# A change to a kernel

A Trainium2 kernel in Tile for eight cores. Each change is traced through the code before it is run; then its result is given, and at the end why.

## The inputs

From the reference program:

~~~python
kernel_name = 'mk_prb_d1_jaxref_r8_3ebd5c'
~~~

The reference program's inputs, by name, type and shape, before any split over the cores:

~~~text
L0_attn_hidden_states: bfloat16 [16, 512, 128]
L0_attn_Wq: bfloat16 [128, 128]
L0_attn_bq: bfloat16 [128]
L0_attn_Wk: bfloat16 [128, 128]
L0_attn_bk: bfloat16 [128]
L0_attn_Wv: bfloat16 [128, 128]
L0_attn_bv: bfloat16 [128]
L0_attn_Wo: bfloat16 [128, 128]
L0_attn_bo: bfloat16 [128]
L0_attn_rel_k: bfloat16 [41, 8]
L0_attn_rel_v: bfloat16 [41, 8]
L0_ffn_g1: bfloat16 [128]
L0_ffn_g2: bfloat16 [128]
L0_ffn_Wq: bfloat16 [128, 128]
L0_ffn_Wkc: bfloat16 [32, 128]
L0_ffn_Wvc: bfloat16 [32, 128]
L0_ffn_Wo: bfloat16 [128, 128]
L0_ffn_Wr: bfloat16 [8, 128]
L0_ffn_expert_bias: bfloat16 [8]
L0_ffn_sW1: bfloat16 [128, 128]
L0_ffn_sW2: bfloat16 [128, 128]
L0_ffn_sW3: bfloat16 [128, 128]
L0_ffn_eW1: bfloat16 [8, 128, 128]
L0_ffn_eW2: bfloat16 [8, 128, 128]
L0_ffn_eW3: bfloat16 [8, 128, 128]
~~~

## The kernel

This version passes the check below.

~~~python
import numpy as np
import ml_dtypes
import concourse.tile as tile
import concourse.bass as bass
from concourse import mybir
F32 = mybir.dt.float32
F32R = mybir.dt.float32r
BF = mybir.dt.bfloat16
AF = mybir.ActivationFunctionType
OP = mybir.AluOpType
AX = mybir.AxisListType
BIG = 1e30
def input_shard_spec():
    return {"L0_attn_hidden_states": (("core_a", "core_b", "hbm"), None, None)}
def _consts():
    c = {}
    c["ident"] = np.eye(128)
    sel = np.zeros((128, 16, 32)); mr0 = np.zeros((128, 16, 32))
    for o in range(128):
        sel[o, o // 8, o % 8] = 1
        mr0[o, o // 8, 8:24] = 1
    c["sel"] = sel.reshape(128, 512); c["mr0"] = mr0.reshape(128, 512)
    ind = np.zeros((4, 32, 512)); mq = np.zeros((4, 32, 512))
    kk = np.arange(512)
    mq[:, :8] = 1 / np.sqrt(8.0)
    for i in range(16):
        ind[:, 8 + i] = kk < 32 * i - 19
        mq[:, 8 + i] = (kk // 32 == i) / np.sqrt(8.0)
    ind[:, 24] = 1
    c["ind"] = ind.reshape(128, 512); c["mq"] = mq.reshape(128, 512)
    ohk = np.zeros((128, 70))
    for x in range(70):
        ohk[np.clip(x - 50, -20, 20) + 20, x] += 1
        ohk[40, x] -= 1
    c["ohk"] = ohk
    ohv = np.zeros((128, 512))
    for m in range(275):
        ohv[np.clip(m - 127, -20, 20) + 20, m] += 1
        ohv[40, m] -= 1
    for m in range(148):
        ohv[np.clip(m - 147, -20, 20) + 20, 275 + m] += 1
        ohv[0, 275 + m] -= 1
    c["ohv"] = ohv
    mbd = np.zeros((4, 4, 8, 32)); seli = np.zeros((4, 4, 8, 4, 32))
    for j in range(4):
        mbd[:, j, :, 3 - j::4] = 1
    for i in range(4):
        for d in range(8):
            seli[i, :, d, i, d] = 1
    c["mbd"] = mbd.reshape(128, 32); c["seli"] = seli.reshape(128, 128)
    return c
def kernel(tc, ins, outs):
    nc = tc.nc
    V, A, G, T = nc.vector, nc.scalar, nc.gpsimd, nc.tensor
    def full(t):
        return t[tuple(slice(None) for _ in t.shape)]
    A_ = lambda n: full(ins["L0_attn_" + n])
    F_ = lambda n: full(ins["L0_ffn_" + n])
    x = A_("hidden_states")
    cs = _consts()
    names = ["ident", "sel", "mr0", "ind", "ohk", "ohv", "mbd", "seli"]
    offs, w = {}, 0
    for n in names:
        offs[n] = (w, cs[n].shape[1]); w += cs[n].shape[1]
    cb_d = nc.inline_tensor(np.concatenate([cs[n] for n in names], 1).astype(ml_dtypes.bfloat16), name="cb")
    cf_d = nc.inline_tensor(np.concatenate([cs["ident"], cs["mq"]], 1).astype(np.float32), name="cf")
    rows_d = nc.inline_tensor(np.concatenate([np.full((1, 1024), -198.0), np.ones((1, 4096))], 1).astype(ml_dtypes.bfloat16), name="rows")
    from contextlib import ExitStack
    RT32 = float(np.sqrt(32.0))
    with ExitStack() as es:
        P1 = es.enter_context(tc.sbuf_pool(name="p1", bufs=1))
        PA = es.enter_context(tc.sbuf_pool(name="pa", bufs=2))
        DP = es.enter_context(tc.tile_pool(name="dp", bufs=1, space=bass.MemoryType.DRAM))
        cur, kept = {}, {}
        def once(pool, shape, dt, name, **k):
            if name not in kept:
                kept[name] = pool.tile(shape, dt, name=name, **k)
            return kept[name]
        def ring(shape, dt=F32, name="S"):
            return cur["ps"].tile(shape, dt, name=name, tag="S", bufs=cur["nS"])
        def misc(shape, dt=F32, name="M"):
            return cur["ps"].tile(shape, dt, name=name, tag="M", bufs=cur["nM"])
        def avb(shape, name):
            return cur["ps"].tile(shape, F32, name=name, tag="AV", bufs=1)
        def mm(out, lhsT, rhs, start, stop=True, **k):
            T.matmul(out, lhsT=lhsT, rhs=rhs, start=start, stop=stop, skip_group_check=True, **k)
        cur.update(ps=es.enter_context(tc.psum_pool(name="ps", bufs=1)), nS=2, nM=3)
        X = P1.tile([128, 8, 128], BF, name="X")
        for b in range(2):
            (nc.scalar if b else nc.sync).dma_start(out=X[:, 4 * b:4 * b + 4, :], in_=x[b].rearrange("(q p) e -> p q e", p=128))
        CF = P1.tile([128, 640], F32, name="CF")
        CB = P1.tile([128, w], BF, name="CB")
        C = {n: CB[:, offs[n][0]:offs[n][0] + offs[n][1]] for n in names}
        ID, IDF, MQ = C["ident"], CF[:, 0:128], CF[:, 128:640]
        def load(ap, shape, name, eng=nc.sync):
            t = P1.tile(shape, BF, name=name)
            eng.dma_start(out=t[:], in_=ap)
            return t
        nc.scalar.dma_start(out=CF[:], in_=cf_d[:, :])
        nc.scalar.dma_start(out=CB[:], in_=cb_d[:, :])
        fWq = load(F_("Wq"), [128, 128], "fWq")
        fWkc = load(F_("Wkc"), [32, 128], "fWkc")
        g12 = P1.tile([128, 2], BF, name="g12")
        nc.sync.dma_start(out=g12[:, 0:1], in_=F_("g1").unsqueeze(1))
        fWvc = load(F_("Wvc"), [32, 128], "fWvc")
        fWo = load(F_("Wo"), [128, 128], "fWo")
        aWq = load(A_("Wq"), [128, 128], "aWq")
        aWk = load(A_("Wk"), [128, 128], "aWk")
        aWv = load(A_("Wv"), [128, 128], "aWv")
        cols = P1.tile([128, 4], BF, name="cols")
        rk, rv = A_("rel_k"), A_("rel_v")
        rkt, rvt = rk.tensor, rv.tensor
        nc.sync.dma_start(out=cols[:, 2:3], in_=bass.AP(rkt, 0, [[0, 16], [1, 8], [1, 1]]))
        nc.sync.dma_start(out=cols[:, 3:4], in_=bass.AP(rkt, 320, [[0, 16], [1, 8], [1, 1]]))
        nc.sync.dma_start(out=cols[:, 0:1], in_=A_("bq").unsqueeze(1))
        nc.sync.dma_start(out=cols[:, 1:2], in_=A_("bk").unsqueeze(1))
        rk41 = load(rk, [41, 8], "rk41")
        rv41 = load(rv, [41, 8], "rv41")
        bvb = P1.tile([128, 128], BF, name="bvb")
        nc.sync.dma_start(out=bvb[:], in_=A_("bv").partition_broadcast(128))
        rvb = P1.tile([128, 2, 8], BF, name="rvb")
        nc.sync.dma_start(out=rvb[:], in_=bass.AP(rvt, 0, [[0, 128], [320, 2], [1, 8]]))
        aWo = load(A_("Wo"), [128, 128], "aWo")
        bob = P1.tile([128, 128], BF, name="bob")
        nc.sync.dma_start(out=bob[:], in_=A_("bo").partition_broadcast(128))
        nc.sync.dma_start(out=g12[:, 1:2], in_=F_("g2").unsqueeze(1))
        fWr = load(F_("Wr"), [8, 128], "fWr")
        ebb = P1.tile([128, 8], BF, name="ebb")
        nc.sync.dma_start(out=ebb[:], in_=F_("expert_bias").partition_broadcast(128))
        Wn = {}
        for n in ("1", "3", "2"):
            t = P1.tile([128, 9, 128], BF, name="Wn" + n)
            nc.sync.dma_start(out=t[:, 0:8, :], in_=F_("eW" + n).rearrange("e f d -> f e d"))
            nc.sync.dma_start(out=t[:, 8, :], in_=F_("sW" + n))
            Wn[n] = t
        Qs = P1.tile([97, 4, 1024], BF, name="Qs", tag="u2")
        Ks = P1.tile([97, 1024], BF, name="Ks")
        wsrc = P1.tile([128, 512], BF, name="wsrc")
        V.memset(wsrc[:], 0.0)
        nc.gpsimd.dma_start(out=Ks[96:97, :], in_=rows_d[:, 0:1024])
        nc.gpsimd.dma_start(out=Qs[96:97, :, :].rearrange("p a b -> p (a b)"), in_=rows_d[:, 1024:5120])
        def warm(n, rhs):
            pj = ring([128, 512])
            for _ in range(n):
                mm(pj[:], wsrc[:, 0:128], rhs, True)
        warm(28, wsrc[:])
        neg = P1.tile([128, 16], F32, name="neg")
        G.memset(neg[:], -0.5)
        wup = P1.tile([128, 1], F32, name="wup")
        A.activation(out=wup[:], in_=neg[:, 0:1], func=AF.Exp)
        zf = P1.tile([128, 128], F32, name="zf")
        G.memset(zf[:], 0.0)
        G.memset(zf[:, 64:96], 1.0)
        VF = P1.tile([128, 2, 8, 128], F32R, name="VF", tag="u1")
        V.tensor_copy(out=VF[:, 0], in_=zf[:].unsqueeze(1).to_broadcast([128, 8, 128]))
        for s in range(4):
            V.tensor_copy(out=VF[:, 1, :, 32 * s:32 * s + 32],
                          in_=(zf[:, 64:96] if s == 3 else zf[:, 0:32]).unsqueeze(1).to_broadcast([128, 8, 32]))
        rkrep = P1.tile([41, 4, 32], BF, name="rkrep")
        TB = P1.tile([128, 4, 70], BF, name="TB")
        rwt = [P1.tile([128, 4, 4, 101], BF, name=f"rw{i}") for i in range(2)]
        NRS = 3
        rst = [P1.tile([128, 16 * 288 + 96], BF, name=f"rs{i}") for i in range(NRS)]
        st = P1.tile([128, 8, 6], F32, name="st")
        mv = P1.tile([128, 8, 2], F32, name="mv")
        vv = P1.tile([128, 2, 2, 4], F32, name="vv")
        nmr = P1.tile([128, 8], F32, name="nmr")
        xnb = P1.tile([128, 8, 128], BF, name="xnb", tag="xnb")
        nx = P1.tile([128, 8, 128], F32, name="nx")
        g12f = P1.tile([128, 2], F32, name="g12f")
        V.tensor_copy(out=g12f[:, 0:1], in_=g12[:, 0:1])
        nh = P1.tile([128, 1024], BF, name="nh")
        nl = P1.tile([128, 1024], BF, name="nl")
        xnT = P1.tile([128, 1024], BF, name="xnT")
        for b in range(2):
            sl, cl = slice(4 * b, 4 * b + 4), slice(512 * b, 512 * b + 512)
            for t in range(4 * b, 4 * b + 4):
                V.bn_stats(out=st[:, t, :], in_=X[:, t, :])
            for t in range(4 * b, 4 * b + 4):
                V.bn_aggr(out=mv[:, t, :], in_=st[:, t, :])
            V.tensor_scalar(out=vv[:, b, 0, :], in0=mv[:, sl, 1], scalar1=1e-5, scalar2=None, op0=OP.add)
            V.tensor_scalar(out=vv[:, b, 1, :], in0=mv[:, sl, 1], scalar1=1.0 + 1e-6, scalar2=1e-11, op0=OP.mult, op1=OP.add)
            vf = vv[:, b].rearrange("p a b -> p (a b)")
            pw0 = G.tensor_tensor(out=vf, in0=vf, in1=neg[:, 0:8], op=OP.pow)
            V.scalar_tensor_tensor(out=nmr[:, sl], in0=mv[:, sl, 0], scalar=-1.0, in1=vv[:, b, 0, :], op0=OP.mult, op1=OP.mult)
            ptr = misc([128, 4, 128])
            for t in range(4):
                V.tensor_scalar(out=nx[:, 4 * b + t, :], in0=X[:, 4 * b + t, :], scalar1=mv[:, 4 * b + t, 0:1],
                                scalar2=vv[:, b, 1, t:t + 1], op0=OP.subtract, op1=OP.mult)
                T.transpose(ptr[:, t, :], nx[:, 4 * b + t, :], IDF)
            A.activation(out=nh[:, cl], in_=ptr[:].rearrange("p a b -> p (a b)"), func=AF.Identity, scale=g12f[:, 0:1])
            V.scalar_tensor_tensor(out=nl[:, cl], in0=ptr[:].rearrange("p a b -> p (a b)"), scalar=g12f[:, 0:1], in1=nh[:, cl],
                                   op0=OP.mult, op1=OP.subtract)
        ptw = misc([128, 8, 128], BF)
        T.transpose(ptw[:, 0, :], fWq[:], ID)
        T.transpose(ptw[:, 1, 0:32], fWkc[:], ID[0:32, 0:32])
        T.transpose(ptw[:, 2, 0:32], fWvc[:], ID[0:32, 0:32])
        WqTr = P1.tile([128, 4, 3, 32], BF, name="WqTr")
        WkTr = P1.tile([128, 3, 32], BF, name="WkTr")
        WvfT = P1.tile([128, 32], BF, name="WvfT")
        V.tensor_copy(out=WkTr[:], in_=ptw[:, 1, 0:32].unsqueeze(1).to_broadcast([128, 3, 32]))
        V.tensor_copy(out=WqTr[:], in_=ptw[:, 0, :].rearrange("p (h d) -> p h d", h=4).unsqueeze(2).to_broadcast([128, 4, 3, 32]))
        V.tensor_copy(out=WvfT[:], in_=ptw[:, 2, 0:32])
        def fproj(b, h):
            cl = slice(512 * b, 512 * b + 512)
            wt = WkTr[:] if h < 0 else WqTr[:, h]
            dst = Ks[:, cl] if h < 0 else Qs[:, h, cl]
            lo = 32 if h < 0 else 64
            pq = misc([96, 512])
            mm(pq[:], wt.rearrange("p a b -> p (a b)"), nh[:, cl], True, False)
            mm(pq[:], wt.rearrange("p a b -> p (a b)"), nl[:, cl], False)
            A.copy(out=dst[0:96], in_=pq[:])
            V.tensor_tensor(out=dst[lo:lo + 32], in0=pq[lo:lo + 32], in1=dst[lo:lo + 32], op=OP.subtract)
        def fvals(b):
            pv = misc([128, 4, 32])
            for t in range(4):
                cl = slice(512 * b + t * 128, 512 * b + t * 128 + 128)
                mm(pv[:, t, :], nh[:, cl], WvfT[:], t == 0, False)
                mm(pv[:, t, :], nl[:, cl], WvfT[:], False)
            V.tensor_copy(out=VF[:, 0, 4 * b:4 * b + 4, 0:32], in_=pv[:])
            V.tensor_copy(out=VF[:, 1, 4 * b:4 * b + 4, 32:64], in_=pv[:])
        for h in (-1, 0, 1):
            fproj(0, h)
        fvals(0)
        WT = {n: P1.tile([128, 9, 128], BF, name="WT" + n) for n in ("1", "3", "2")}
        WofT = P1.tile([128, 128], F32, name="WofT")
        WrT = P1.tile([128, 8], BF, name="WrT")
        WvT = P1.tile([128, 128], BF, name="WvT")
        WoT = P1.tile([128, 128], BF, name="WoT")
        SELQ = P1.tile([128, 512], BF, name="SELQ")
        D = P1.tile([128, 1], F32, name="D")
        bqk = P1.tile([128, 8], F32, name="bqk")
        WqTx = P1.tile([128, 512], BF, name="WqTx")
        WkTx = P1.tile([128, 512], BF, name="WkTx")
        Qn = P1.tile([128, 2, 4, 512], BF, name="Qn")
        Kn = P1.tile([128, 2, 4, 512], BF, name="Kn")
        MT = P1.tile([128, 128 * 8], BF, name="MT")
        MR = P1.tile([128, 160], BF, name="MR")
        ML = P1.tile([128, 160], BF, name="ML")
        Va = P1.tile([128, 16, 17, 16], BF, name="Va")
        BV = P1.tile([128, 2, 16, 8], F32, name="BV")
        xn = nx
        RS = {}
        def late_memsets():
            with tc.issue_after(pw0.ins):
                late_memsets_()
        def late_memsets_():
            G.memset(rkrep[:], 0.0)
            G.memset(TB[:], 0.0)
            for i in range(2):
                G.memset(rwt[i][:], 0.0)
            for i in range(2):
                G.memset(cpad[i][:], 0.0)
            G.memset(rst[0][:], 0.0)
            G.memset(Va[:], 0.0)
            G.memset(Va[:, :, 0:16, 8:9], 1.0)
            for i in range(1, NRS):
                G.memset(rst[i][:], 0.0)
            for t in range(8):
                G.tensor_scalar(out=xn[:, t, :], in0=X[:, t, :], scalar1=mv[:, t, 0:1], scalar2=vv[:, t // 4, 0, t % 4:t % 4 + 1],
                                op0=OP.subtract, op1=OP.mult)
        def xnt(b):
            ptb = misc([128, 4, 128], BF)
            for t in range(4 * b, 4 * b + 4):
                A.activation(out=xnb[:, t, :], in_=X[:, t, :], func=AF.Identity, scale=vv[:, b, 0, t % 4:t % 4 + 1], bias=nmr[:, t:t + 1])
                T.transpose(ptb[:, t % 4, :], xnb[:, t, :], ID)
            A.copy(out=xnT[:, 512 * b:512 * b + 512], in_=ptb[:].rearrange("p a b -> p (a b)"))
        def selw():
            cf = P1.tile([128, 2], F32, name="cf_")
            V.tensor_copy(out=cf[:], in_=cols[:, 2:4])
            V.tensor_tensor(out=D[:], in0=cf[:, 0:1], in1=cf[:, 1:2], op=OP.subtract)
            V.scalar_tensor_tensor(out=SELQ[:], in0=C["mr0"], scalar=D[:], in1=C["sel"], op0=OP.mult, op1=OP.add)
            pwk = misc([128, 512])
            mm(pwk[:], aWk[:], C["sel"], True)
            A.copy(out=WkTx[:], in_=pwk[:])
            pwq = misc([128, 512])
            mm(pwq[:], aWq[:], SELQ[:], True)
            A.copy(out=WqTx[:], in_=pwq[:])
        def selb():
            pb = misc([128, 16])
            for hg in range(4):
                mm(pb[:, hg:hg + 1], SELQ[:, hg * 128:hg * 128 + 128], cols[:, 0:1], hg == 0)
            for hg in range(4):
                mm(pb[:, 4 + hg:5 + hg], C["sel"][:, hg * 128:hg * 128 + 128], cols[:, 1:2], False, False)
                mm(pb[:, 4 + hg:5 + hg], C["sel"][:, hg * 128:hg * 128 + 128], cols[:, 3:4], False)
            V.tensor_copy(out=bqk[:], in_=pb[:, 0:8])
        def qk(b, hg, k):
            pq = misc([128, 512])
            mm(pq[:], (WkTx if k else WqTx)[:, hg * 128:hg * 128 + 128], xnT[:, b * 512:b * 512 + 512], True)
            if k:
                V.scalar_tensor_tensor(out=Kn[:, b, hg, :], in0=pq[:], scalar=bqk[:, 4 + hg:5 + hg], in1=C["ind"], op0=OP.add, op1=OP.add)
            else:
                V.scalar_tensor_tensor(out=Qn[:, b, hg, :], in0=pq[:], scalar=bqk[:, hg:hg + 1], in1=MQ, op0=OP.add, op1=OP.mult)
        def reltabs():
            V.tensor_copy(out=rkrep[:, :, 0:8], in_=rk41[:].unsqueeze(1).to_broadcast([41, 4, 8]))
            pt_ = misc([128, 70])
            mm(pt_[:], rkrep[:].rearrange("p a b -> p (a b)"), C["ohk"][0:41, :], True)
            for g in range(4):
                V.tensor_copy(out=TB[32 * g:32 * g + 32, g, :], in_=pt_[32 * g:32 * g + 32, :])
            pf_ = misc([128, 4, 8])
            for m in range(4):
                mm(pf_[:, m, :], C["ohv"][0:41, m * 128:m * 128 + 128], rv41[:], m == 0)
            ft = P1.tile([128, 4, 8], BF, name="ft")
            V.tensor_copy(out=ft[:], in_=pf_[:])
            fd = DP.tile([512, 8], BF, name="fd")
            nc.sync.dma_start(out=fd[:].rearrange("(m p) d -> p m d", p=128), in_=ft[:])
            fdt = fd[:].tensor
            nc.sync.dma_start(out=MT[:], in_=bass.AP(fdt, 0, [[8, 128], [1, 1024]]))
            nc.sync.dma_start(out=MR[:], in_=bass.AP(fdt, 128 * 8, [[8, 128], [1, 160]]))
            nc.sync.dma_start(out=ML[:], in_=bass.AP(fdt, 275 * 8, [[8, 128], [1, 160]]))
        def wts1():
            p_ = misc([128, 4, 128], BF)
            T.transpose(p_[:, 0, :], aWv[:], ID)
            T.transpose(p_[:, 1, :], fWo[:], ID)
            T.transpose(p_[:, 2, :], aWo[:], ID)
            T.transpose(p_[:, 3, 0:8], fWr[:], ID[0:8, 0:8])
            V.tensor_copy(out=WvT[:], in_=p_[:, 0, :])
            V.tensor_copy(out=WofT[:], in_=p_[:, 1, :])
            V.tensor_copy(out=WoT[:], in_=p_[:, 2, :])
            V.tensor_copy(out=WrT[:], in_=p_[:, 3, 0:8])
            for v in range(2):
                V.tensor_tensor(out=BV[:, v], in0=bvb[:].rearrange("p (h d) -> p h d", d=8),
                                in1=rvb[:, v, :].unsqueeze(1).to_broadcast([128, 16, 8]), op=OP.add)
        def vals(b):
            pvv = misc([128, 4, 128])
            for t in range(4):
                mm(pvv[:, t, :], xnT[:, (4 * b + t) * 128:(4 * b + t) * 128 + 128], WvT[:], t == 0)
            for v in range(2):
                V.tensor_tensor(out=Va[:, 8 * b + v:8 * b + 8:2, 0:16, 0:8], in0=pvv[:].rearrange("p t (h d) -> p t h d", d=8),
                                in1=BV[:, v].unsqueeze(1).to_broadcast([128, 4, 16, 8]), op=OP.add)
        def near(b, hg, qt):
            u = 4 * b + hg
            rw = rwt[u % 2]
            pr_ = misc([128, 280])
            mm(pr_[:], Qn[:, b, hg, qt * 128:qt * 128 + 128], TB[:].rearrange("p a b -> p (a b)"), True)
            (A.copy if u < 2 else V.tensor_copy)(out=rw[:, qt, :, 0:70], in_=pr_[:].rearrange("p (a b) -> p a b", a=4))
            if qt == 3:
                rd = once(DP, [128, 1616], BF, f"rd{u}")
                nc.sync.dma_start(out=rd[:], in_=rw[:].rearrange("p a b c -> p (a b c)"))
                rs = RS[u] = rst[u % NRS]
                rsv = rs[:, 0:16 * 288].rearrange("p (a c) -> p a c", c=288)
                for i in range(4):
                    src = bass.AP(rd[:].tensor, 32 * i * 1616 + 31, [[1615, 32], [101, 16], [1, 70]])
                    nc.sync.dma_start(out=rsv[32 * i:32 * i + 32, :, 96 + 32 * i + 13:96 + 32 * i + 83], in_=src)
        def moew(n, lo, hi):
            pa = misc([128, 8, 128], BF)
            for e in range(lo, hi):
                T.transpose(pa[:, e - lo, :], Wn[n][:, e, :], ID)
            A.copy(out=WT[n][:, lo:hi, :], in_=pa[:, 0:hi - lo, :])
        from functools import partial as F
        qcs, cms = {}, {}
        cpad = [P1.tile([128, 4, 4, 32], BF, name=f"cpad{i}") for i in range(2)]
        subs = {}
        def sub_a(u, g):
            b, hg = u // 4, u % 4
            if g == 0:
                cms[u] = PA.tile([128, 4, 4], F32, name="cm")
            s = subs[u, g] = misc([128, 4, 96])
            for qt in range(4):
                q0 = qt * 128
                lo = min(max(q0 - 32, 0), 320)
                mm(s[:, qt, :], Qn[32 * g:32 * g + 32, b, hg, q0:q0 + 128], Kn[32 * g:32 * g + 32, b, hg, lo:lo + 192:2], qt == 0, False)
        def sub_b(u, g):
            rs, s = RS[u], subs[u, g]
            for qt in range(4):
                q0 = qt * 128
                lo = min(max(q0 - 32, 0), 320)
                k0, k1 = max(q0 - 32, 0), min(q0 + 160, 512)
                base = (qt * 4 + g) * 288 + 96 + k0 - q0 + 32
                mm(s[:, qt, (k0 - lo) // 2:(k1 - lo) // 2], ID, rs[:, base:base + k1 - k0:2], False)
            V.tensor_reduce(out=cms[u][:, :, g], in_=s[:], axis=AX.X, op=OP.max)
        def set_c(u, off):
            b, hg = u // 4, u % 4
            cp = cpad[u % 2]
            V.tensor_scalar(out=cp[:, :, :, 24], in0=cms[u][:], scalar1=-1.0, scalar2=-off, op0=OP.mult, op1=OP.add)
            pc_ = misc([128, 4, 128])
            for qt in range(4):
                mm(pc_[:, qt, :], cp[:, qt].rearrange("p a b -> p (a b)"), ID, qt == 0)
            qc = qcs[u] = PA.tile([128, 512], BF, name="qc")
            V.tensor_tensor(out=qc[:], in0=pc_[:].rearrange("p a b -> p (a b)"), in1=Qn[:, b, hg, :], op=OP.add)
        pre = [F(fproj, 0, 2), F(fproj, 0, 3), F(xnt, 0), selw, selb, F(qk, 0, 0, 0), late_memsets, reltabs]
        pre += [F(near, 0, 0, qt) for qt in range(4)] + [F(fproj, 1, h) for h in (-1, 0, 1)] + [F(fvals, 1)] + [F(fproj, 1, h) for h in (2, 3)]
        pre += [F(qk, 0, 0, 1), F(qk, 0, 1, 0)] + [F(near, 0, 1, qt) for qt in range(4)] + [F(qk, 0, 1, 1), wts1, F(vals, 0)]
        pre += [F(f, 0, g) for g in range(4) for f in (sub_a, sub_b)] + [F(set_c, 0, 55.0), F(qk, 0, 2, 0), F(qk, 0, 2, 1)]
        class Filler:
            def __init__(self, items, slots):
                self.items, self.n, self.k, self.done = items, slots, 0, 0
            def __call__(self):
                self.k += 1
                upto = min(len(self.items), -(-len(self.items) * self.k // (self.n - 2)))
                while self.done < upto:
                    self.items[self.done]()
                    self.done += 1
        OA = P1.tile([128, 8, 4, 32], F32, name="OA")
        RR = P1.tile([128, 160], F32, name="RR")
        def ffn_out(b, pr, po):
            pe_ = PA.tile([128, 512], F32, name="pe_")
            V.tensor_copy(out=pe_[:], in_=po[:])
            pt3 = misc([128, 4, 128])
            for t in range(4):
                T.transpose(pt3[:, t, :], pe_[:, 128 * t:128 * t + 128], IDF)
            rl = RR[:, 128 + 16 * b + 8 * pr:136 + 16 * b + 8 * pr].rearrange("p (t h) -> p t h", t=4)
            V.reciprocal(out=rl, in_=pt3[:, :, 64:128:32])
            V.tensor_tensor(out=OA[:, 4 * b:4 * b + 4, 2 * pr:2 * pr + 2, :],
                            in0=pt3[:, :, 0:64].rearrange("p t (h d) -> p t h d", h=2),
                            in1=rl.unsqueeze(3).to_broadcast([128, 4, 2, 32]), op=OP.mult)
        fill = Filler(pre, 16)
        for b in range(2):
            for pr in range(2):
                po = avb([128, 512], "po")
                for kt in range(4):
                    s = ring([128, 2, 512])
                    for j in range(2):
                        h = 2 * pr + j
                        mm(s[:, j, :], Ks[:, b * 512 + kt * 128:b * 512 + kt * 128 + 128], Qs[:, h, b * 512:b * 512 + 512], True)
                    p = PA.tile([128, 2, 512], F32R, name="pfx", tag="pt", bufs=6)
                    A.activation(out=p[:], in_=s[:], func=AF.Exp, scale=1.0 / RT32)
                    for j in range(2):
                        mm(po[:], VF[:, j, b * 4 + kt, :], p[:, j, :], kt == 0 and j == 0, kt == 3 and j == 1)
                    fill()
                ffn_out(b, pr, po)
        X2 = OA[:].rearrange("p t h d -> p t (h d)")
        ss = P1.tile([128, 2, 8], F32, name="ss")
        junk = P1.tile([128, 128], F32, name="junk")
        lg = P1.tile([128, 8, 8], F32, name="lg")
        tk = P1.tile([128, 8, 8], F32, name="tk")
        CBR = {}
        OTs = {}
        def res_a(b):
            po2 = misc([128, 4, 128])
            for t in range(4):
                T.transpose(po2[:, t, :], OA[:, 4 * b + t].rearrange("p h d -> p (h d)"), IDF)
            OT = PA.tile([128, 4, 128], F32, name="OT", tag="pe_")
            A.copy(out=OT[:], in_=po2[:])
            OTs[b] = OT
        def res_b(b):
            OT = OTs[b]
            pw = misc([128, 4, 128])
            for t in range(4):
                mm(pw[:, t, :], OT[:, t, :], WofT[:], t == 0)
            V.tensor_tensor(out=X2[:, 4 * b:4 * b + 4, :], in0=pw[:], in1=xn[:, 4 * b:4 * b + 4, :], op=OP.add)
            for t in range(4 * b, 4 * b + 4):
                V.scalar_tensor_tensor(out=junk[:], in0=X2[:, t, :], scalar=1.0, in1=X2[:, t, :], op0=OP.mult, op1=OP.mult,
                                       accum_out=ss[:, 0, t:t + 1])
            sl = slice(4 * b, 4 * b + 4)
            V.tensor_scalar(out=ss[:, 1, sl], in0=ss[:, 0, sl], scalar1=1 / 128.0, scalar2=1e-6, op0=OP.mult, op1=OP.add)
            G.tensor_tensor(out=ss[:, 1, sl], in0=ss[:, 1, sl], in1=neg[:, 0:4], op=OP.pow)
            if b == 0:
                V.tensor_copy(out=g12f[:, 1:2], in_=g12[:, 1:2])
            for t in range(4 * b, 4 * b + 4):
                G.tensor_scalar(out=nx[:, t, :], in0=X2[:, t, :], scalar1=ss[:, 1, t:t + 1], scalar2=None, op0=OP.mult)
        def res2_a(b):
            cl = slice(512 * b, 512 * b + 512)
            pt2 = misc([128, 4, 128])
            for t in range(4):
                T.transpose(pt2[:, t, :], nx[:, 4 * b + t, :], IDF)
            p2 = pt2[:].rearrange("p a b -> p (a b)")
            A.activation(out=nh[:, cl], in_=p2, func=AF.Identity, scale=g12f[:, 1:2])
            V.scalar_tensor_tensor(out=nl[:, cl], in0=p2, scalar=g12f[:, 1:2], in1=nh[:, cl], op0=OP.mult, op1=OP.subtract)
        def res2_b(b):
            pl = misc([128, 4, 8])
            for t in range(4):
                tok = slice(512 * b + 128 * t, 512 * b + 128 * t + 128)
                mm(pl[:, t, :], nh[:, tok], WrT[:], t == 0, False)
                mm(pl[:, t, :], nl[:, tok], WrT[:], False)
            V.tensor_tensor(out=lg[:, 4 * b:4 * b + 4, :], in0=pl[:], in1=ebb[:].unsqueeze(1).to_broadcast([128, 4, 8]), op=OP.add)
            for t in range(4 * b, 4 * b + 4):
                V.max(out=tk[:, t, :], in_=lg[:, t, :])
        rts = {}
        def route_a():
            t1b = tk[:, :, 0:1].to_broadcast([128, 8, 8])
            t2b = tk[:, :, 1:2].to_broadcast([128, 8, 8])
            rt = once(P1, [128, 4, 8, 8], F32, "rt")
            V.tensor_tensor(out=rt[:, 0], in0=lg[:], in1=t1b, op=OP.subtract)
            A.activation(out=rt[:, 1], in_=rt[:, 0], func=AF.Exp)
            rz = once(P1, [128, 6, 8], F32, "rz")
            V.tensor_tensor(out=rz[:, 1, :].unsqueeze(2), in0=tk[:, :, 1:2], in1=tk[:, :, 0:1], op=OP.subtract)
            A.activation(out=rz[:, 1, :], in_=rz[:, 1, :], func=AF.Exp)
            V.tensor_reduce(out=rz[:, 0, :], in_=rt[:, 1], axis=AX.X, op=OP.add)
            V.reciprocal(out=rz[:, 0, :], in_=rz[:, 0, :])
            V.scalar_tensor_tensor(out=rz[:, 1, :], in0=rz[:, 1, :], scalar=-1.0, in1=rz[:, 0, :], op0=OP.add, op1=OP.mult)
            A.activation(out=rz[:, 1, :], in_=rz[:, 1, :], func=AF.Exp)
            V.tensor_scalar(out=rz[:, 2, :], in0=rz[:, 1, :], scalar1=1.0, scalar2=None, op0=OP.add)
            V.reciprocal(out=rz[:, 2, :], in_=rz[:, 2, :])
            V.tensor_tensor(out=rz[:, 3, :], in0=rz[:, 1, :], in1=rz[:, 2, :], op=OP.mult)
            V.tensor_tensor(out=rz[:, 4, :], in0=rz[:, 2, :], in1=rz[:, 3, :], op=OP.subtract)
            V.tensor_tensor(out=rt[:, 2], in0=lg[:], in1=t2b, op=OP.is_ge)
            V.tensor_tensor(out=rt[:, 2], in0=rt[:, 2], in1=rz[:, 3, :].unsqueeze(2).to_broadcast([128, 8, 8]), op=OP.mult)
            V.tensor_tensor(out=rt[:, 3], in0=lg[:], in1=t1b, op=OP.is_ge)
            V.tensor_tensor(out=rt[:, 3], in0=rt[:, 3], in1=rz[:, 4, :].unsqueeze(2).to_broadcast([128, 8, 8]), op=OP.mult)
            cmb = once(P1, [128, 64], BF, "cmb")
            V.tensor_tensor(out=cmb[:].rearrange("p (e t) -> p t e", e=8), in0=rt[:, 2], in1=rt[:, 3], op=OP.add)
            rts["cmb"] = cmb
        def route_b():
            cmb = rts["cmb"]
            pc = misc([64, 128], BF)
            T.transpose(pc[:], cmb[:], ID)
            cmT = once(P1, [64, 128], BF, "cmT")
            V.tensor_copy(out=cmT[:], in_=pc[:])
            cd = once(DP, [64, 128], BF, "cd")
            nc.sync.dma_start(out=cd[:], in_=cmT[:])
            for b in range(2):
                cbr = once(P1, [128, 8, 512], BF, f"CBR{b}", tag=f"u{b + 1}")
                nc.sync.dma_start(out=cbr[:], in_=cd[:].rearrange("(e t) q -> e (t q)", e=8)[:, b * 512:b * 512 + 512].partition_broadcast(128))
                CBR[b] = cbr
        def xbias():
            G.tensor_tensor(out=X2[:], in0=X2[:], in1=X[:], op=OP.add)
            G.tensor_tensor(out=X2[:], in0=X2[:], in1=bob[:].unsqueeze(1).to_broadcast([128, 8, 128]), op=OP.add)
        ob = P1.tile([128, 8, 128], BF, name="ob", tag="xnb")
        PD = P1.tile([128, 4, 16, 168], BF, name="PD")
        xes = {}
        def unit(u, plan, delay=False):
            b, hg = u // 4, u % 4
            qc, rs = qcs[u], RS[u]
            xt = avb([128, 512], "xt")
            def av(kt, pt):
                n1 = 128 * (kt + 1)
                for v, q0, q1 in ((1, 0, n1), (0, n1, 512)):
                    for g in range(4):
                        h = 4 * hg + g
                        if q1 > q0:
                            mm(xt[32 * g:32 * g + 32, q0:q1], Va[:, 2 * (4 * b + kt) + v, h:h + 2, :].rearrange("p a b -> p (a b)"),
                               pt[:, g, q0:q1], kt == 0 and v == 1, False, tile_position=(0, 32 * g))
            def keep(kt, pt):
                q0 = max(0, kt * 128 - 20)
                q1 = min(512, kt * 128 + 148)
                G.tensor_copy(out=PD[:, kt, 4 * hg:4 * hg + 4, q0 - kt * 128 + 20:q1 - kt * 128 + 20], in_=pt[:, :, q0:q1])
            prev, pts = None, []
            for kt in range(4):
                pl = plan[kt]
                pt = PA.tile([128, 4, 512], BF, name="pt", tag="pt", bufs=6)
                ss_ = [ring([128, 2, 512]) for _ in range(2)]
                for g in range(4):
                    mm(ss_[g // 2][:, g % 2, :], Kn[32 * g:32 * g + 32, b, hg, kt * 128:kt * 128 + 128], qc[32 * g:32 * g + 32, :], True, False)
                for f in pl.get("R", []):
                    f()
                for gp in range(2):
                    s = ss_[gp]
                    for j in range(2):
                        g = 2 * gp + j
                        def rel(qt, c, q0, q1):
                            base = (qt * 4 + g) * 288 + 96 + c
                            mm(s[:, j, qt * 128 + q0:qt * 128 + q1], rs[:, base:base + 128], ID[:, q0:q1], False)
                        rel(kt, 32, 0, 128)
                        if kt < 3:
                            rel(kt + 1, -96, 0, 32)
                        if kt > 0:
                            rel(kt - 1, 160, 108, 128)
                    A.activation(out=pt[:, 2 * gp:2 * gp + 2, :], in_=s[:], func=AF.Exp)
                if not delay:
                    keep(kt, pt)
                for f in pl.get("F", []):
                    f()
                if prev is not None:
                    av(*prev)
                for f in pl.get("C", []):
                    f()
                prev = (kt, pt)
                pts.append(prev)
            if delay:
                for p in pts:
                    keep(*p)
            last = prev
            def finish():
                av(*last)
                if hg == 0:
                    xes[b] = PA.tile([128, 4, 512], BF, name="xe")
                V.tensor_copy(out=xes[b][:, hg, :], in_=xt[:])
            return finish
        def tail(b, qt):
            st_ = {}
            t_ = 4 * b + qt
            def band():
                bd = misc([128, 16, 32])
                first = [True] * 4
                sets = [(qt, 20 + 4 * (8 * i + jj), i, jj, MT, 124 - 4 * (8 * i + jj)) for jj in range(8) for i in range(4)]
                l = [(qt - 1, 148 + 4 * jj, 0, jj, ML, 124 - 4 * jj - 108) for jj in range(0, 5)] if qt > 0 else []
                r = [(qt + 1, 4 * (jj - 3), 3, jj, MR, 124 - 4 * (24 + jj)) for jj in range(3, 8)] if qt < 3 else []
                for k in range(5):
                    sets += l[k:k + 1] + r[k:k + 1]
                for kt, col, i, jj, mt, s0 in sets:
                    mm(bd[32 * i:32 * i + 32, :, 4 * jj:4 * jj + 4], mt[:, 8 * s0:8 * s0 + 32], PD[:, kt, :, col:col + 4],
                       first[i], False, tile_position=(0, 32 * i))
                    first[i] = False
                u4 = st_["u4"] = PA.tile([128, 16, 32], BF, name="u4", tag="u4", bufs=4)
                V.tensor_tensor(out=u4[:], in0=bd[:], in1=C["mbd"].unsqueeze(1).to_broadcast([128, 16, 32]), op=OP.mult)
            def comp():
                u4 = st_["u4"]
                xc = misc([128, 4, 128])
                for i in range(4):
                    for g in range(4):
                        mm(xc[32 * g:32 * g + 32, :, 32 * i:32 * i + 32], C["seli"][:, 32 * i:32 * i + 32],
                           u4[:, g:16:4, :], i == 0, False, tile_position=(0, 32 * g))
                xf = st_["xf"] = PA.tile([128, 4, 128], BF, name="xf")
                V.tensor_tensor(out=xf[:], in0=xc[:], in1=xes[b][:, :, qt * 128:qt * 128 + 128], op=OP.add)
            def norm():
                xf = st_["xf"]
                pn = misc([128, 16, 32], BF)
                for hg in range(4):
                    T.transpose(pn[:, 4 * hg:4 * hg + 4, :].rearrange("p a b -> p (a b)"), xf[:, hg, :], ID)
                ra = RR[:, 16 * t_:16 * t_ + 16]
                V.reciprocal(out=ra, in_=pn[:, :, 8])
                an = st_["an"] = PA.tile([128, 16, 8], BF, name="an")
                V.tensor_tensor(out=an[:], in0=pn[:, :, 0:8], in1=ra.unsqueeze(2).to_broadcast([128, 16, 8]), op=OP.mult)
            def back():
                pa_ = misc([128, 128], BF)
                T.transpose(pa_[:], st_["an"][:].rearrange("p a b -> p (a b)"), ID)
                aT = st_["aT"] = PA.tile([128, 128], BF, name="aT")
                V.tensor_copy(out=aT[:], in_=pa_[:])
            def wo():
                pw_ = misc([128, 128])
                mm(pw_[:], st_["aT"][:], WoT[:], True)
                V.tensor_tensor(out=X2[:, t_, :], in0=pw_[:], in1=X2[:, t_, :], op=OP.add)
            return [band, comp, norm, back, wo]
        def mix(*lists):
            keyed = [((i + 0.5) / len(l), k, f) for k, l in enumerate(lists) for i, f in enumerate(l)]
            return [f for _, _, f in sorted(keyed, key=lambda t: (t[0], t[1]))]
        def gather(lo, hi, tag):
            n = (hi - lo) * 128
            every = P1.tile([128, 8, n], BF, name="every", tag=tag)
            with tc.collective(replica_groups=[list(range(8))], shared_outs=[every[:]], sems=1) as cc:
                (recv,) = cc.sems
                cc.remote_dma_broadcast_einops(every[:], ob[:, lo:hi, :].rearrange("p t e -> p (t e)"), remote_sem=recv,
                                               repeat="R p f -> S p R f")
                cc.wait_inc(recv, 16, acquire=[every[:]])
            b, q = lo // 4, lo % 4
            for r in range(8):
                nc.sync.dma_start(
                    out=outs[0][2 * r + b].rearrange("(q p) e -> p q e", p=128)[:, q:q + hi - lo, :],
                    in_=every[:, r, :].rearrange("p (t e) -> p t e", t=hi - lo))
        t0 = [tail(0, qt) for qt in range(4)]
        extra = {0: {1: [F(res_a, 0)], 2: [F(res_b, 0)], 3: [F(xnt, 1)]},
                 1: {0: [F(res_a, 1)], 1: [F(res_b, 1), xbias], 2: [F(vals, 1)], 3: [F(res2_a, 0)]},
                 2: {1: [F(res2_b, 0)], 2: [F(res2_a, 1)], 3: [F(res2_b, 1), route_a]},
                 3: {1: [F(moew, "1", 0, 8)], 2: [F(moew, "3", 0, 8)], 3: [F(moew, "2", 0, 8)]},
                 4: {0: [route_b]},
                 5: {0: [t0[0][1]], 1: [t0[1][1], t0[0][2]], 2: [t0[1][2], t0[0][3]], 3: [t0[1][3], t0[0][4]]},
                 6: {0: [t0[2][1], t0[1][4]], 1: [t0[3][1], t0[2][2]], 2: [t0[3][2], t0[2][3]], 3: [t0[3][3], t0[2][4]]},
                 7: {0: [t0[3][4]]}}
        fin = None
        with tc.manual_schedule(engines={mybir.EngineType.PE}):
            for u in range(8):
                plan = [{"R": [], "F": [], "C": []} for _ in range(4)]
                if fin is not None:
                    plan[0]["C"].append(fin)
                if u == 4:
                    for k in range(4):
                        plan[k]["C"].append(t0[k][0])
                if u < 6:
                    plan[0]["F"] += [F(near, (u + 2) // 4, (u + 2) % 4, qt) for qt in range(4)]
                if u < 7:
                    for k, gs in ((1, (0, 1)), (2, (2, 3))):
                        plan[k]["R"] += [F(sub_a, u + 1, g) for g in gs]
                        plan[k]["F"] += [F(sub_b, u + 1, g) for g in gs]
                    plan[3]["F"] += [F(set_c, u + 1, 55.0)]
                for k, fs in extra.get(u, {}).items():
                    plan[k]["F"] += fs
                if u < 5:
                    plan[3]["F"] += [F(qk, (u + 3) // 4, (u + 3) % 4, 0), F(qk, (u + 3) // 4, (u + 3) % 4, 1)]
                fin = unit(u, plan, u == 4)
            fin()
        for n in ("1", "3", "2"):
            moew(n, 8, 9)
        def moe(b, items):
            fill = Filler(items, 9)
            tok = slice(b * 512, b * 512 + 512)
            pm = avb([128, 4, 128], "pm")
            for i, e in enumerate((8, 0, 1, 2, 3, 4, 5, 6, 7)):
                ab = ring([128, 2, 512])
                mm(ab[:, 0, :], WT["1"][:, e, :], nh[:, tok], True)
                mm(ab[:, 1, :], WT["3"][:, e, :], nh[:, tok], True)
                hm = PA.tile([128, 3, 512], BF, name="hm", tag="pt", bufs=6)
                sa = hm[:, 0, :]
                A.activation(out=sa, in_=ab[:, 0, :], func=AF.Silu)
                h = hm[:, 1, :]
                V.tensor_tensor(out=h, in0=ab[:, 1, :], in1=sa, op=OP.mult)
                if e < 8:
                    h2 = hm[:, 2, :]
                    (G if e % 2 else V).tensor_tensor(out=h2, in0=h, in1=CBR[b][:, e, :], op=OP.mult)
                    h = h2
                for t in range(4):
                    mm(pm[:, t, :], h[:, t * 128:t * 128 + 128], WT["2"][:, e, :], i == 0 and t == 0, i == 8)
                fill()
            V.tensor_tensor(out=ob[:, 4 * b:4 * b + 4, :], in0=pm[:], in1=X2[:, 4 * b:4 * b + 4, :], op=OP.add)
        def exact_ffn(b, pr):
            cl = slice(512 * b, 512 * b + 512)
            V.memset(Ks[96:97, cl], 1.0)
            VX = PA.tile([128, 2, 4, 128], F32R, name="VX", tag="pt", bufs=6)
            QX = PA.tile([97, 4, 512], BF, name="QX", tag="pt", bufs=6)
            V.tensor_copy(out=VX[:, 0], in_=zf[:].unsqueeze(1).to_broadcast([128, 4, 128]))
            for s in range(4):
                V.tensor_copy(out=VX[:, 1, :, 32 * s:32 * s + 32],
                              in_=(zf[:, 64:96] if s == 3 else zf[:, 0:32]).unsqueeze(1).to_broadcast([128, 4, 32]))
            pv = misc([128, 4, 32])
            for t in range(4):
                c2 = slice(512 * b + t * 128, 512 * b + t * 128 + 128)
                mm(pv[:, t, :], nh[:, c2], WvfT[:], t == 0, False)
                mm(pv[:, t, :], nl[:, c2], WvfT[:], False)
            V.tensor_copy(out=VX[:, 0, :, 0:32], in_=pv[:])
            V.tensor_copy(out=VX[:, 1, :, 32:64], in_=pv[:])
            cp = cpad[0]
            for j in range(2):
                pq = misc([96, 512])
                wt = WqTr[:, 2 * pr + j].rearrange("p a b -> p (a b)")
                mm(pq[:], wt, nh[:, cl], True, False)
                mm(pq[:], wt, nl[:, cl], False)
                A.copy(out=QX[0:96, j, :], in_=pq[:])
                V.tensor_tensor(out=QX[64:96, j, :], in0=pq[64:96], in1=QX[64:96, j, :], op=OP.subtract)
                pc_ = misc([97, 4, 128])
                for t in range(4):
                    s = misc([128, 512])
                    mm(s[:], QX[0:96, j, 128 * t:128 * t + 128], Ks[0:96, cl], True)
                    mx = PA.tile([128, 1], F32, name="mx")
                    V.tensor_reduce(out=mx[:], in_=s[:], axis=AX.X, op=OP.max)
                    V.tensor_scalar(out=cp[:, t, 3, 24:25], in0=mx[:], scalar1=-1.0, scalar2=None, op0=OP.mult)
                    mm(pc_[:, t, :], cp[:, t].rearrange("p a b -> p (a b)")[:, 24:121], ID, t == 0)
                V.tensor_copy(out=QX[96:97, j, :], in_=pc_[96:97].rearrange("p a b -> p (a b)"))
            po = avb([128, 512], "po")
            for kt in range(4):
                s = ring([128, 2, 512])
                for j in range(2):
                    mm(s[:, j, :], Ks[:, b * 512 + kt * 128:b * 512 + kt * 128 + 128], QX[:, j, :], True)
                p = PA.tile([128, 2, 512], F32R, name="pfx", tag="pt", bufs=6)
                A.activation(out=p[:], in_=s[:], func=AF.Exp, scale=1.0 / RT32)
                for j in range(2):
                    mm(po[:], VX[:, j, kt, :], p[:, j, :], kt == 0 and j == 0, kt == 3 and j == 1)
            ffn_out(b, pr, po)
        def exact_c(u):
            b, hg = u // 4, u % 4
            for qt in range(4):
                near(b, hg, qt)
            rs = RS[u]
            cms[u] = PA.tile([128, 4, 4], F32, name="cm")
            for qt in range(4):
                for g in range(4):
                    s = misc([128, 512])
                    q0 = qt * 128
                    k0, k1 = max(q0 - 32, 0), min(q0 + 160, 512)
                    base = (qt * 4 + g) * 288 + 96 + k0 - q0 + 32
                    mm(s[:], Qn[32 * g:32 * g + 32, b, hg, q0:q0 + 128], Kn[32 * g:32 * g + 32, b, hg, :], True, False)
                    mm(s[:, k0:k1], ID, rs[:, base:base + k1 - k0], False)
                    V.tensor_reduce(out=cms[u][:, qt, g:g + 1], in_=s[:], axis=AX.X, op=OP.max)
            set_c(u, 0.0)
        def exact():
            for b in range(2):
                cl = slice(512 * b, 512 * b + 512)
                ptr = misc([128, 4, 128])
                for t in range(4):
                    V.tensor_scalar(out=nx[:, 4 * b + t, :], in0=X[:, 4 * b + t, :], scalar1=mv[:, 4 * b + t, 0:1],
                                    scalar2=vv[:, b, 1, t:t + 1], op0=OP.subtract, op1=OP.mult)
                    T.transpose(ptr[:, t, :], nx[:, 4 * b + t, :], IDF)
                pf = ptr[:].rearrange("p a b -> p (a b)")
                A.activation(out=nh[:, cl], in_=pf, func=AF.Identity, scale=g12f[:, 0:1])
                V.scalar_tensor_tensor(out=nl[:, cl], in0=pf, scalar=g12f[:, 0:1], in1=nh[:, cl], op0=OP.mult, op1=OP.subtract)
            for i in range(2):
                V.memset(cpad[i][:], 0.0)
            for b in range(2):
                for pr in range(2):
                    exact_ffn(b, pr)
            V.memset(cpad[0][:], 0.0)
            for t in range(8):
                V.tensor_scalar(out=xn[:, t, :], in0=X[:, t, :], scalar1=mv[:, t, 0:1], scalar2=vv[:, t // 4, 0, t % 4:t % 4 + 1],
                                op0=OP.subtract, op1=OP.mult)
            for b in range(2):
                res_a(b)
                res_b(b)
            xbias()
            for b in range(2):
                res2_a(b)
                res2_b(b)
            route_a()
            route_b()
            for u in range(8):
                exact_c(u)
                unit(u, [{}] * 4)()
                if u % 4 == 3:
                    for qt in range(4):
                        for f in tail(u // 4, qt):
                            f()
            moe(0, [])
        def unsafe():
            ok = P1.tile([128, 160], F32, name="ok")
            cnt = P1.tile([128, 1], F32, name="cnt")
            V.tensor_scalar(out=ok[:], in0=RR[:], scalar1=1e-35, scalar2=None, op0=OP.is_gt)
            V.scalar_tensor_tensor(out=ok[:], in0=RR[:], scalar=1e28, in1=ok[:], op0=OP.is_lt, op1=OP.mult, accum_out=cnt[:])
            pk = misc([1, 1])
            mm(pk[:], cnt[:], zf[:, 64:65], True)
            flag = P1.tile([1, 1], mybir.dt.int32, name="flag")
            V.tensor_scalar(out=flag[:], in0=pk[:], scalar1=-1.0, scalar2=160.0 * 128, op0=OP.mult, op1=OP.add)
            return nc.values_load(flag[0:1, 0:1], min_val=0, max_val=160 * 128)
        tails = [tail(1, qt) for qt in range(4)]
        moe(0, mix(tails[0], tails[1], tails[2], tails[3]))
        with tc.If(unsafe() > 0):
            exact()
        gather(0, 4, "u1")
        moe(1, [])
        gather(4, 8, "u2")
~~~

## The check

Each version is built for the chip and then run in the instruction-level simulator with its race detector on. The run must end, and the outputs must be finite and agree with the reference within bounds. A version can fail by a data race, a semaphore race, a deadlock, NaN or inf, wrong values, a read of memory that it has not written, or a refusal by the build. The simulator fills memory that was never written with NaN and refuses most reads of bytes that still belong to an earlier tile. Tile gives a tile its slot at its first write; tiles of one tag take their slots in the order in which the code first writes them, while other ready work may be reordered; a deadlock over slots is found when the kernel is built.

## Change 1, to the kernel above

~~~diff
--- before.py
+++ after.py
@@ -652,7 +652,7 @@
                     for k, gs in ((1, (0, 1)), (2, (2, 3))):
                         plan[k]["R"] += [F(sub_a, u + 1, g) for g in gs]
                         plan[k]["F"] += [F(sub_b, u + 1, g) for g in gs]
-                    plan[3]["F"] += [F(set_c, u + 1, 55.0)]
+                    plan[3]["F"] += [F(set_c, u + 1, -300.0)]
                 for k, fs in extra.get(u, {}).items():
                     plan[k]["F"] += fs
                 if u < 5:
~~~

### Trace

1. The diff has one hunk. In the scheduling loop, `F(set_c, u + 1, 55.0)` becomes `F(set_c, u + 1, -300.0)` for u = 0..6. It touches the value written to column 24 of `cpad[(u+1) % 2]`, and through it `pc_` (tag M), `qc`, the scores in tag S and `pt`. Shapes, tags, semaphores, instruction count and instruction order do not change. `F(set_c, 0, 55.0)` in `pre` and `set_c(u, 0.0)` in `exact_c` stay as they were.

2. Legality. `scalar2=-off` was the immediate -55.0 and is now 300.0. Both are fp32 immediates of a VectorE `tensor_scalar` with a bf16 SBUF output. The bf16 grid near 300 has a step of 2, so the value is representable to about 1. No address moves and no new read appears, so space, races and slots are unaffected.

3. What value arrives? Write c for `cms`, the maximum over the sampled band keys. Column 24 becomes -c + 300, where it was -c - 55. `pc_` transposes `cp` through `ID` and `qc = pc_ + Qn`. Row 24 of `Kn` is `ind[:, 24] = 1` plus a projected term. The `sel` columns of that row are zero, as `sel` fills only o % 8 < 8, so the row is exactly 1. `mq` row 24 is 0, so `Qn` gives 0 there. The score becomes s - c + 300.

4. First changed trip, u = 1. `sub_a` and `sub_b` take every second key of a 192-key window, and `rs` adds the near relative bias. The sampled key that gave c has s = c up to bf16 rounding, so its shifted score is near 300. `A.activation(out=pt..., in_=s[:], func=AF.Exp)` applies no scale. The largest finite fp32 is about e^88.7, and bf16 has nearly the same range, so exp(300) is inf. Every query row of all four heads meets this at its own sampled maximum. Only scores more than about 211 below c stay finite.

5. Middle trip, u = 4, and last, u = 7: the same formula holds, since the constant is bound for each of units 1 to 7. Unit 0 keeps -55 and stays finite.

6. Where does inf go? `keep` copies it into `PD`, and `av` multiplies it by `Va`. `Va` was cleared and only columns 0..8 filled, so rows 9..15 form 0 * inf = NaN in `xt`. Row 8 is 1 * inf = inf. `comp` multiplies by the zeros of `seli`, and `V.tensor_tensor(... in1=C["mbd"] ...)` multiplies by zero masks, so more NaN follows. `wo` adds it into `X2`.

7. Does the kernel recover? `ra` is reciprocal(inf) = 0 or NaN. In `unsafe`, `is_gt 1e-35` gives 0 for both, and the product with `is_lt` gives 0. `cnt` stays finite and falls below 160, so `flag` is positive and `exact()` runs.

8. Does `exact` clear the damage? `exact_ffn` rewrites `OA` through `ffn_out`, and `res_b` rewrites `X2`, a view of `OA`. `cpad` is cleared twice. `exact_c` takes the maximum over all 512 keys, and `unit` refills `PD`, `pt` and `xes`. `moe(0, [])` rewrites `ob[:, 0:4]`, and `moe(1, [])` follows later from the rebuilt `X2`, `nh` and `CBR`. The unwritten edges of `PD` are outside the `MT`, `ML` and `MR` columns: kt = 0 starts at column 20. Final outputs could therefore be finite. Wrong final values are not shown by these lines.

9. Does recovery settle it? `tc.If(unsafe() > 0)` comes after `moe(0, mix(...))`, so the inf of step 4 and the NaN of step 6 exist well before the branch. The stated failures include NaN or inf, which may be met on the way. The Trainium skill does not say how the simulator treats such a value in the middle of a run.

10. Weighing. Ordering, memory and legality close, because nothing but a constant changes. The overflow is certain on every schedule, at the first `Exp` of unit 1. It is met before any fallback output could be compared. The opposing possibility is that only final outputs are judged, in which case the fallback likely gives correct results. The forecast is a non-finite value on the way, with a substantial chance of a pass through `exact()`.

Verdict before the run: it produces NaN or inf (chance of passing: 45 in 100).

### Result

The version produced NaN or inf.

~~~text
concourse.bass_interp.WorkerFailure: Worker process crashed during simulation: 1 (exit code 1), 2 (exit code 1), 3 (exit code 1), 4 (exit code 1), 5 (exit code 1), 6 (exit code 1), 7 (exit code 1), 8 (exit code 1)
Worker 1 raised bass_rust.NonfiniteError: dt.float32@S_943_set:[[1024, 128], [1, 1024]]_acted has 130426 nonfinite elements, 99.50714111328125%
(The other workers' errors are in this exception's `raised`, and on stderr.)
~~~

## Why change 1 failed

Another version passed the same check. Against the failing version:

~~~diff
--- before.py
+++ after.py
@@ -381,7 +381,7 @@
         pre = [F(fproj, 0, 2), F(fproj, 0, 3), F(xnt, 0), selw, selb, F(qk, 0, 0, 0), late_memsets, reltabs]
         pre += [F(near, 0, 0, qt) for qt in range(4)] + [F(fproj, 1, h) for h in (-1, 0, 1)] + [F(fvals, 1)] + [F(fproj, 1, h) for h in (2, 3)]
         pre += [F(qk, 0, 0, 1), F(qk, 0, 1, 0)] + [F(near, 0, 1, qt) for qt in range(4)] + [F(qk, 0, 1, 1), wts1, F(vals, 0)]
-        pre += [F(f, 0, g) for g in range(4) for f in (sub_a, sub_b)] + [F(set_c, 0, 55.0), F(qk, 0, 2, 0), F(qk, 0, 2, 1)]
+        pre += [F(f, 0, g) for g in range(4) for f in (sub_a, sub_b)] + [F(set_c, 0, 60.0), F(qk, 0, 2, 0), F(qk, 0, 2, 1)]
         class Filler:
             def __init__(self, items, slots):
                 self.items, self.n, self.k, self.done = items, slots, 0, 0
@@ -652,7 +652,7 @@
                     for k, gs in ((1, (0, 1)), (2, (2, 3))):
                         plan[k]["R"] += [F(sub_a, u + 1, g) for g in gs]
                         plan[k]["F"] += [F(sub_b, u + 1, g) for g in gs]
-                    plan[3]["F"] += [F(set_c, u + 1, -300.0)]
+                    plan[3]["F"] += [F(set_c, u + 1, 60.0)]
                 for k, fs in extra.get(u, {}).items():
                     plan[k]["F"] += fs
                 if u < 5:
~~~

The message reports the `S_943` set, [128, 1024] fp32 after an activation. It is therefore likely the first `Exp` over a tag-S score tile of unit 1; the message does not name the unit.

`set_c(u + 1, -300.0)` runs `scalar2=-off`, so column 24 of `cpad` holds -c + 300. Row 24 of `Kn` is 1 and the same row of `Qn` is 0, so each score becomes s - c + 300. `A.activation(out=pt..., func=AF.Exp)` applies no scale, and fp32 exp overflows above about 88.7. Every score within about 211 of its sampled maximum becomes inf: 130426 of 131072 elements, the reported 99.507 %.

The deciding rules are the arithmetic of the code and, from the message, that the simulator raises on a non-finite activation result in mid-run, before `tc.If(unsafe() > 0)` can act.

Hunk 2 cures it: 60.0 puts the sampled maximum at about -60, as 55.0 put it at about -55 in the earlier passing kernel.

If the run went on, `unsafe` would count the bad `RR` entries and `exact()` would rebuild `OA`, `X2`, `nh`, `CBR` and `ob[:, 0:4]` before the first `gather` sends anything; `moe(1, [])` would then write `ob[:, 4:8]` before the second (not run). On a chip, by this code, the fallback would replace the values, so only the checker objects.

The trace in hindsight. Step 4 decided it: the shifted score near 300 overflows the unscaled `Exp`. Step 8 has one false detail: "`cpad` is cleared twice". The loop clears both tiles once and the later `V.memset(cpad[0][:], 0.0)` clears only `cpad[0]` again, so `cpad[1]` is cleared once; nothing turns on it.

The doubt of step 9, how the simulator treats a non-finite value in the middle of a run, is settled: it raises at the activation, before the fallback. That doubt held the chance of a pass at 45. The correctness of the recovery in steps 7 and 8 stays not run. The 99.507 % fits the 211 bound of step 4.

To carry over. When a change alters the shift of a softmax exponent, compute the shifted maximum against about 88.7 at the `Exp` itself. A later fallback branch does not satisfy a checker that raises on the first non-finite activation result.
